# A change to a kernel

A Trainium2 kernel in raw Bass. Each change is traced through the code before it is run; then its result is given, and at the end why.

## The inputs

From the reference program:

~~~python
kernel_name = 'mk_xattn_ffn_d1_seqx_r4_57d4df'
~~~

The reference program's inputs, by name, type and shape:

~~~text
x: float32 [16, 112, 256]
ctx_1024: float32 [16, 375, 256]
mask_BxS2_ik0: int32 [16, 375]
L0_xattn_Wq: float32 [256, 256]
L0_xattn_bq: float32 [256]
L0_xattn_Wk: float32 [256, 256]
L0_xattn_bk: float32 [256]
L0_xattn_Wv: float32 [256, 256]
L0_xattn_bv: float32 [256]
L0_xattn_Wo: float32 [256, 256]
L0_xattn_bo: float32 [256]
L0_ffn_router_w: float32 [256, 8]
L0_ffn_w1: float32 [8, 256, 512]
L0_ffn_w2: float32 [8, 512, 256]
~~~

## The kernel

This version passes the check below. Parts that the changes do not touch are left out, as marked.

~~~python
from contextlib import ExitStack
import concourse.bass as bass
from concourse import mybir
F32 = mybir.dt.float32
F32R = mybir.dt.float32r
I32 = mybir.dt.int32
ALU = mybir.AluOpType
ACT = mybir.ActivationFunctionType
AX = mybir.AxisListType
P = 128
B, S, D = 16, 112, 256
C = 375
# ... lines 13 to 15 left out
KD = D // P
# ... lines 17 to 21 left out
T = B * S
NT = T // P
GB = 4
NG = B // GB
SG = GB * S
TG = 2 * P
# ... lines 28 to 34 stand in the diff
NEG_HI = -1000079360.0
NEG_LO = NEG - NEG_HI
LN_EPS = 1e-5
GATE_EPS = 1e-9
# ... lines 39 to 49 left out
class Batch:
    def __init__(self, i, off):
        self.i, self.off = i, off
        self.par, self.turn, self.n = off % 2, i + off // 2, 2 * i + off
        self.ring, self.lap = off % RINGS, off // RINGS
    def after(self, k):
        return Batch(self.i, self.off + k)
def xattn_moe_kernel(nc, x_rows, x_tiles, ctx_t, mask, wq_t, wk_t, wv_t, wo_t, bq, bk, bv, bo,
                     router_w, w1, w2, out):
    ctx = ExitStack()
    with ctx:
        def sem(name):
            return ctx.enter_context(nc.semaphore(name))
        base = (nc.sbuf_base + 63) // 64 * 64
        cursor = {"at": base, "top": base}
        def sb(name, shape, dt=F32):
            size = 4
            for n in shape[1:]:
                size *= n
            off = cursor["at"]
            cursor["at"] += (size + 63) // 64 * 64
            cursor["top"] = max(cursor["top"], cursor["at"])
            return nc.alloc_sbuf_tensor_at(name, shape, dt, offset=off)
        ident = sb("ident", [P, P])
        th = sb("attn_t_hi", [P, KD, T], F32R)
        tl = sb("attn_t_lo", [P, KD, T], F32R)
        wh = sb("attn_w_hi", [P, 4, KD, D], F32R)
        wl = sb("attn_w_lo", [P, 4, KD, D], F32R)
# ... lines 78 to 80 left out
        bo_b = sb("bo_b", [P, D])
        bq_c = sb("bq_c", [P, KD])
        bk_c = sb("bk_c", [P, KD])
        bv_c = sb("bv_c", [P, KD])
        stats = sb("stats", [P, B, 6])
        moments = sb("moments", [P, B, 2])
        std = sb("std", [P, B])
# ... lines 88 to 97 stand in the diff
        shared = cursor["at"]
        xh = [sb(f"x_t_hi{p}", [P, KD, SG], F32R) for p in range(2)]
        xl = [sb(f"x_t_lo{p}", [P, KD, SG], F32R) for p in range(2)]
        q_end = cursor["at"]
        def expert_buffers(p):
            return (sb(f"w1_hi{p}", [P, KD, F], F32R), sb(f"w1_lo{p}", [P, KD, F], F32R),
                    sb(f"w2_hi{p}", [P, KF, D], F32R), sb(f"w2_lo{p}", [P, KF, D], F32R))
        cursor["at"] = shared
        expert_even = expert_buffers(0)
        cursor["at"] = max(q_end, cursor["at"])
        attn_start = cursor["at"]
# ... lines 109 to 137 left out
        queries_end, cursor["at"] = cursor["at"], xr_at
        ks.append(sb(f"k_stack{RINGS - 1}", [P, HALF, CP], F32R))
        qs.append(sb(f"q_stack{RINGS - 1}", [P, HALF, 2 * S], F32R))
        assert cursor["at"] <= xr_at + 4 * (B * D + KD * SG), "the last ring lies where x and the first q_hi were"
        cursor["at"] = queries_end
        cursor["at"] = attn_start
        x2 = sb("x2", [P, NT, D])
        assert cursor["at"] <= attn_start + 6 * KD * CP * 4, "x2 lies where the context's parts were"
        hidden_at = cursor["at"]
        hf = [sb(f"h_f32{p}", [P, KF, TG]) for p in range(2)]
        hh = [sb(f"h_hi{p}", [P, KF, TG], F32R) for p in range(2)]
        hl = [sb(f"h_lo{p}", [P, KF, TG], F32R) for p in range(2)]
        hidden_end, cursor["at"] = cursor["at"], hidden_at
        is_place = sb("is_place", [P, TOP, NT, P], F32R)
        is_its_block = sb("is_its_block", [P, TOP, NT, NB])
        block_token = sb("block_token", [P, TOP, NT, NB], F32R)
        assert cursor["at"] <= hidden_end, "the lists are made where the hidden rows come"
# ... lines 155 to 160 stand in the diff
        gates = [sb(f"gate{n}", [P, NT, E]) for n in range(7)]
        chosen = sb("chosen_experts", [P, TOP, NT, E])
        of_chosen = sb("of_chosen", [P, TOP, NT, E])
        both = sb("both_experts", [P, NT + 1, E], F32R)
        gcol = [sb(f"gate_col{n}", [P, NT]) for n in range(4)]
        place = sb("place", [P, TOP, NT])
        place_i = sb("place_i", [P, TOP, NT], I32)
        block_i = sb("block_of_i", [P, TOP, NT], I32)
        block_of = sb("block_of", [P, TOP, NT])
        in_block = sb("in_block", [P, TOP, NT])
        weight = sb("weight", [P, TOP, NT])
        weight_hi = sb("weight_hi", [P, TOP, NT], F32R)
        weight_lo = sb("weight_lo", [P, TOP, NT], F32R)
        block_weight = sb("block_weight", [P, TOP, NT, 2, NB], F32R)
        spare = sb("spare", [P, NB])
        token_i = sb("token_of_row", [P, NB], I32)
        row_weight = sb("weight_of_row", [P, NB])
        row_weight_lo = sb("weight_lo_of_row", [P, NB])
        nw = [sb(f"newton{n}", [P, NT]) for n in range(4)]
        st2 = sb("stats2", [P, NT, 6])
        mo2 = sb("moments2", [P, NT, 2])
        rph = sb("router_padded_hi", [P, KD, P], F32R)
        rpl = sb("router_padded_lo", [P, KD, P], F32R)
        logits_t = [sb(f"logits_t{p}", [E, TG]) for p in range(2)]
        zeros = sb("zeros", [P, D])
        ones = sb("ones", [P, P], F32R)
        earlier = sb("earlier", [P, P], F32R)
        block_start = sb("block_start", [P, E, T // TG])
        rows_below = sb("rows_below", [P, E, E])
        step_no = sb("step_no", [1, STEPS, E])
        is_block = sb("is_block", [P, E, T // TG])
# ... lines 192 to 195 left out
        passed = sb("passed", [1, STEPS, E])
        step_expert = sb("step_expert", [1, STEPS])
        expert_of = sb("expert_of_step", [1, STEPS], I32)
        w_raw = w_raw0, (sb("w1_raw1", [P, KD, F]), sb("w2_raw1", [P, KF, D]))
        w1h, w1l, w2h, w2l = zip(expert_even, expert_buffers(1))
        assert cursor["top"] <= nc.sbuf_usable_end, (cursor, nc.sbuf_usable_end)
        ps = ctx.enter_context(nc.psum_tensor("ps", [P, 8, 512], F32))
        mask_scratch = nc.dram_tensor("mask_scratch", [B, 4, CP], F32).ap()
# ... lines 204 to 210 stand in the diff
        q_stacked = [sem(f"q_stacked{p}") for p in range(RINGS)]
        mx_stacked = [sem(f"mx_stacked{p}") for p in range(RINGS)]
        q_written = [sem(f"q_written{p}") for p in range(2)]
        bias_in, vo_bias_in, xr_first_in, xr_rest_in, x2_in, rw_in = (sem(n) for n in (
            "bias_in", "vo_bias_in", "xr_first_in", "xr_rest_in", "x2_in", "rw_in"))
        zeros_set, const_set, ident_set, filled = (sem(n) for n in (
            "zeros_set", "const_set", "ident_set", "filled"))
        wh_ready, wl_ready, rw_ready = (sem(n) for n in (
            "wh_ready", "wl_ready", "rw_ready"))
        ch_ready, cl_ready = (sem(n) for n in ("ch_ready", "cl_ready"))
        keep_in = [sem(f"keep_in{p}") for p in range(2)]
        mask_in, mask_pad, masked_set, mask_rows_ready, mask_written = (sem(n) for n in (
            "mask_in", "mask_pad", "masked_set", "mask_rows_ready", "mask_written"))
        kproj_done, kf_ready, kh_ready, kl_ready = (sem(n) for n in (
            "kproj_done", "kf_ready", "kh_ready", "kl_ready"))
        vproj_done, vx_ready = (sem(n) for n in (
            "vproj_done", "vx_ready"))
        smax_done, max_read, maxt_done, mx_ready = (sem(n) for n in (
            "smax_done", "max_read", "maxt_done", "mx_ready"))
        st_done, pf_ready, pv_done = (sem(n) for n in (
            "st_done", "pf_ready", "pv_done"))
        ot_ready, ott_done, rsum_ready, an_ready, at_done = (sem(n) for n in (
            "ot_ready", "ott_done", "rsum_ready", "an_ready", "at_done"))
        th_ready, tl_ready = (sem(n) for n in (
            "th_ready", "tl_ready"))
        stats_ready, mom_ready, std_ready, rstd_ready, xn_ready = (sem(n) for n in (
            "stats_ready", "mom_ready", "std_ready", "rstd_ready", "xn_ready"))
        xt_done, xh_ready, xl_ready = (sem(n) for n in (
            "xt_done", "xh_ready", "xl_ready"))
        qproj_done, qf_ready, qh_ready, ql_ready = (sem(n) for n in (
            "qproj_done", "qf_ready", "qh_ready", "ql_ready"))
        xb_ready, oproj_done, resid_added, chain_step, xn2_ready = (sem(n) for n in (
            "xb_ready", "oproj_done", "resid_added", "chain_step", "xn2_ready"))
        ft_done, fh_ready, fl_ready, route_done = (sem(n) for n in (
            "ft_done", "fh_ready", "fl_ready", "route_done"))
        pads_set, padded, lt_ready, logits_done = (sem(n) for n in (
            "pads_set", "padded", "lt_ready", "logits_done"))
        logits_read, shifted_ready, gate_exp = (sem(n) for n in (
            "logits_read", "shifted_ready", "gate_exp"))
        h_done, hf_ready, hh_ready, hl_ready, w1h_ready, w1l_ready, w2h_ready, w2l_ready = (sem(n) for n in (
# ... lines 251 to 265 stand in the diff
        block = ctx.enter_context(nc.Block())
        def early(b, n):
            return isinstance(b.n, int) and b.n < n
        def has(b):
            return not isinstance(b.n, int) or 0 <= b.n < B
        def is_step(t):
            return not isinstance(t.n, int) or 0 <= t.n < STEPS
        @block.sync
        def _(sp):
            def load_ctx(b):
                if not early(b, 2):
                    sp.wait_ge(ch_ready, b.n - 1)
                    sp.wait_ge(cl_ready, b.n - 1)
                for k in range(KD):
                    sp.dma_start(c_raw[b.par][:, k, 0:C], ctx_t[k, :, bass.ds(b.n, 1), :]
                                 .rearrange("p a n -> p (a n)")).then_inc(ctx_in[b.par], 16)
            def load_keep(b):
                if not early(b, 2):
                    sp.wait_ge(kf_ready, KD * (b.n - 1))
                sp.dma_start(keep[b.par][:, :], keep_scratch[bass.ds(b.n, 1), :].to_broadcast([P, CP]))\
                    .then_inc(keep_in[b.par], 16)
            def stack_queries(b):
# ... lines 288 to 291 left out
                for a in range(2):
                    row = PARTS * DK * a
                    sp.dma_start(qs[b.ring][row:row + PARTS * DK, :, S * a:S * (a + 1)].bitcast(F32),
                                 q_scratch[a, :, :, S * b.n:S * (b.n + 1)]
                                 .rearrange("c (d q) n -> (c d) q n", q=HALF)).then_inc(q_stacked[b.ring], 16)
                sp.dma_start(ks[b.ring][R_MASK:ROWS, :, :].bitcast(F32),
                             mask_scratch[b.n:b.n + 1, :, :].rearrange("a p n -> p a n")
                             .to_broadcast([4, HALF, CP])).then_inc(q_stacked[b.ring], 16)
            def stack_keys(b):
                for c, src in enumerate((kh, kh, kl)):
                    if c != 1:
                        sp.wait_ge((kh_ready, kl_ready)[c // 2], b.n + 1)
                    for a in range(2):
                        row = DK * (PARTS * a + c)
                        sp.dma_start(ks[b.ring][row:row + DK, :, :].bitcast(F32), src[:, a, :].bitcast(F32))\
                            .then_inc(k_stacked[b.ring], 16)
            def stack_max(b):
                for r in range(2):
                    sp.wait_ge(mx_ready, 2 * b.n + r + 1)
                    sp.dma_start(qs[b.ring][R_MAX + r:R_MAX + r + 1, :, :].bitcast(F32)
                                 .rearrange("p q (a n) -> p (q a) n", a=2), mx[:, r, :].bitcast(F32))\
                        .then_inc(mx_stacked[b.ring], 16)
            def turn(b):
# ... lines 315 to 323 left out
            def load_rows(group, done):
                sp.dma_start(xr[:, group, :], x_rows[group].rearrange("b s d -> s b d")).then_inc(done, 16)
# ... lines 326 to 354 left out
            sp.dma_start(bo_b[:, :], bo.to_broadcast([P, D])).then_inc(vo_bias_in, 16)
# ... lines 356 to 373 left out
                sp.wait_ge(q_written[p], 96 * NG // 2)
            for b in range(B):
                turn(Batch(0, b))
# ... lines 377 to 393 stand in the diff
                if not early(t, 2):
                    sp.wait_ge(low_ready, t.n - 1)
                sp.dma_start(w_raw[t.par][part][:, :, :], w[bass.ds(e, 1), :, :, :].rearrange("a k p n -> p (a k) n"))\
                    .then_inc(arrived[t.par], 16)
# ... lines 398 to 401 left out
            def step(t):
                if is_step(t.after(2)):
                    load_w1(t.after(2))
                if is_step(t.after(1)):
                    load_w2(t.after(1))
            zeroth = Batch(0, 0)
            load_w1(zeroth)
            load_w2(zeroth)
# ... lines 410 to 418 stand in the diff
            for p in range(2):
                last = pool.memset(c_raw[p][:, :, C:CP], 0.0)
            last.then_inc(zeros_set, 1)
# ... lines 422 to 424 left out
            pool.affine_select(out=ident[:, :], in_=ident[:, :], compare_op=ALU.not_equal, fill=1.0, base=0,
                               pattern=[[-1, P]], channel_multiplier=1).then_inc(ident_set, 1)
            pool.wait_ge(ident_set, 2)
            def ctx_low(b):
                pool.wait_ge(ch_ready, b.n + 1)
                pool.tensor_tensor(cl[b.par][:, :, :], c_raw[b.par][:, :, :], ch[b.par][:, :, :].bitcast(F32),
                                   ALU.subtract).then_inc(cl_ready, 1)
            def key_low(b):
                pool.wait_ge(kh_ready, b.n + 1)
                if not early(b, 1):
                    before = b.after(-1)
                    pool.wait_ge(k_stacked[before.ring], 96 * (before.lap + 1))
                pool.tensor_tensor(kl[:, :, :], kf[:, :, :], kh[:, :, :].bitcast(F32), ALU.subtract)\
                    .then_inc(kl_ready, 1)
            def mask_rows():
                pool.wait_ge(mask_in, 16)
                pool.wait_ge(mask_pad, 1)
                pool.tensor_scalar(masked[:, :], m_all[:, :], 0.0, None, ALU.is_equal).then_inc(masked_set, 1)
# ... lines 443 to 478 left out
            query_low(3)
            for p in range(2):
                pool.wait_ge(q_written[p], 96 * NG // 2)
# ... lines 482 to 490 stand in the diff
            def turn(b):
                if has(b.after(2)):
                    key_low(b.after(2))
                if has(b.after(3)):
                    ctx_low(b.after(3))
            for b in range(B + 1):
                turn(Batch(0, b))
# ... lines 498 to 502 left out
            pool.memset(zeros[:, :], 0.0).then_inc(tri_set, 1)
            pool.wait_ge(tri_set, 1)
            pool.affine_select(out=earlier[:, :], in_=ones[:, :].bitcast(F32), compare_op=ALU.is_gt, fill=0.0, base=0,
                               pattern=[[1, P]], channel_multiplier=-1).then_inc(tri_set, 1)
            pool.wait_ge(x2_in, 16)
            pool.wait_ge(vo_bias_in, 16)
            for g in range(NTG):
                pair = slice(2 * g, 2 * g + 2)
                pool.tensor_tensor(x2[:, pair, :], x2[:, pair, :],
                                   bo_b[:, :].rearrange("p (a n) -> p a n", a=1).to_broadcast([P, 2, D]),
                                   ALU.add).then_inc(xb_ready, 1)
            def token_of(t, a):
# ... lines 515 to 542 stand in the diff
                act.wait_ge(aw_in[n], 16)
                act.copy(wh[:, n, :, :], wraw[n]).then_inc(wh_ready, 1)
            def ctx_high(b):
                act.wait_ge(ctx_in[b.par], 32 * (b.turn + 1))
                if early(b, 2):
# ... lines 548 to 550 left out
                act.copy(ch[b.par][:, :, :], c_raw[b.par][:, :, :]).then_inc(ch_ready, 1)
            def key_high(b):
                act.wait_ge(kf_ready, 2 * (b.n + 1))
                if not early(b, 1):
                    before = b.after(-1)
                    act.wait_ge(k_stacked[before.ring], 96 * (before.lap + 1))
                act.copy(kh[:, :, :], kf[:, :, :]).then_inc(kh_ready, 1)
            def values(b, last):
                v = vx[b.par][:, :, :, 0:DK]
# ... lines 560 to 630 left out
            def turn(b):
# ... lines 632 to 666 left out
            def w1_high(t):
                act.wait_ge(w1_in[t.par], 16 * (t.turn + 1))
                if not early(t, 2):
                    act.wait_ge(h_done, t.n - 1)
                act.copy(w1h[t.par][:, :, :], w_raw[t.par][0][:, :, :]).then_inc(w1h_ready, 1)
            def silu(t):
                act.wait_ge(h_done, t.n + 1)
                if not early(t, 2):
                    act.wait_ge(hl_ready, t.n - 1)
                    act.wait_ge(y_done, t.n - 1)
                src = ps[:, 2 * t.par:2 * t.par + 2, :].rearrange("p a (b n) -> p (a b) n", b=2)
                act.activation(hf[t.par][:, :, :], src, ACT.Silu).then_inc(hf_ready, 1)
                act.activation(hh[t.par][:, :, :], src, ACT.Silu).then_inc(hh_ready, 1)
            def w2_high(t):
                act.wait_ge(w2_in[t.par], 16 * (t.turn + 1))
                if not early(t, 2):
                    act.wait_ge(y_done, t.n - 1)
                act.copy(w2h[t.par][:, :, :], w_raw[t.par][1][:, :, :]).then_inc(w2h_ready, 1)
            def step(t):
                if is_step(t.after(1)):
                    w1_high(t.after(1))
                    rows_high(t.after(1))
                if is_step(t):
                    silu(t)
                    w2_high(t)
            def copy_logits_t(g):
# ... lines 693 to 695 left out
                act.copy(logits_t[g % 2][:, :], ps[0:E, BK_LT, 0:TG]).then_inc(lt_ready, 1)
            for g in range(NTG):
                flat_high(g)
                if g >= 1:
                    copy_logits_t(g - 1)
            copy_logits_t(NTG - 1)
            act.wait_ge(shifted_ready, 1)
# ... lines 703 to 708 stand in the diff
                dve.wait_ge(wh_ready, n + 1)
                dve.tensor_tensor(wl[:, n, :, :], wraw[n], wh[:, n, :, :].bitcast(F32), ALU.subtract)\
                    .then_inc(wl_ready, 1)
            def keys(b, t):
                if t == 0:
                    dve.wait_ge(keep_in[b.par], 16 * (b.turn + 1))
                    if not early(b, 1):
                        dve.wait_ge(kl_ready, b.n)
                dve.wait_ge(kproj_done, 2 * b.n + t + 1)
                dve.scalar_tensor_tensor(out=kf[:, t, :], in0=ps[:, BK_KV + t, 0:CP], scalar=bk_c[:, t:t + 1],
                                         in1=keep[b.par][:, :], op0=ALU.add, op1=ALU.mult).then_inc(kf_ready, 1)
            def attn_low(b):
                dve.wait_ge(th_ready, KD * (b.n + 1))
                for k in range(KD):
                    col = slice(S * b.n, S * (b.n + 1))
                    dve.scalar_tensor_tensor(out=tl[:, k, col], in0=ps[:, BK_AT, S * k:S * (k + 1)],
                                             scalar=bv_c[:, k:k + 1], in1=th[:, k, col].bitcast(F32),
                                             op0=ALU.add, op1=ALU.subtract).then_inc(tl_ready, 1)
# ... lines 727 to 733 left out
            def max_rows(b):
                dve.wait_ge(maxt_done, b.n + 1)
                if not early(b, 1):
                    before = b.after(-1)
                    dve.wait_ge(mx_stacked[before.ring], 32 * (before.lap + 1))
# ... lines 739 to 742 left out
            def normalise(b):
# ... lines 744 to 750 left out
                dve.tensor_tensor(ah[:, :].rearrange("p (a q d) -> p q a d", a=2, q=HALF), o[:, :, :, 0:DK],
                                  rsum[:, :].rearrange("p (q a b) -> p q a b", a=2, b=1)
                                  .to_broadcast([S, HALF, 2, DK]), ALU.mult).then_inc(an_ready, 1)
# ... lines 754 to 765 left out
            def normalise_x(g):
# ... lines 767 to 770 left out
                for b in range(GB * g, GB * (g + 1)):
                    dve.tensor_scalar(xr[:, b, :], xr[:, b, :], moments[0:S, b, 0:1], rstd[0:S, b:b + 1],
                                      ALU.subtract, ALU.mult).then_inc(xn_ready, 1)
# ... lines 774 to 777 left out
            def queries(g):
                for t in range(KD):
# ... lines 780 to 782 left out
                    dve.tensor_scalar(qf[:, t, :], ps[:, (2, BK_OUT)[t], 0:SG], bq_c[:, t:t + 1], DK ** -0.5,
                                      ALU.add, ALU.mult).then_inc(qf_ready, 1)
# ... lines 785 to 818 left out
            def turn(b):
# ... lines 820 to 835 left out
            def step(ins):
                n_steps[0] += 1
                ins.then_inc(chain_step, 1)
                dve.wait_ge(chain_step, n_steps[0])
            def residual(g):
                dve.wait_ge(oproj_done, g + 1)
                dve.wait_ge(xb_ready, g + 1)
                dve.tensor_tensor(x2[:, 2 * g:2 * g + 2, :], ps[:, g, :].rearrange("p (n d) -> p n d", n=2),
                                  x2[:, 2 * g:2 * g + 2, :], ALU.add).then_inc(resid_added, 1)
                if g >= 1:
                    row_stats(g - 1)
            def row_stats(g):
                dve.wait_ge(resid_added, g + 1)
# ... lines 849 to 887 left out
            def find_first():
                dve.wait_ge(logits_done, NTG)
# ... lines 890 to 907 left out
            def place_rows():
# ... lines 909 to 913 left out
                step(dve.tensor_tensor(blocks_to[:, :, :], blocks[:, :].rearrange("p (a e) -> p a e", a=1)
                                       .to_broadcast([P, E, E]), rows_below[:, :, :], ALU.mult))
                step(dve.tensor_reduce(first_row[:, :], blocks_to[:, :, :], AX.X, ALU.add))
                step(dve.tensor_tensor(t0[:, :, :], ps[:, BK_RANK, 0:NT * E].rearrange("p (n e) -> p n e", n=NT),
                                       first_row[:, :].rearrange("p (a e) -> p a e", a=1).to_broadcast([P, NT, E]),
                                       ALU.add))
                step(dve.tensor_tensor(of_chosen[:, :, :, :], each_choice(t0), chosen[:, :, :, :], ALU.mult))
                step(dve.tensor_reduce(place[:, :, :], of_chosen[:, :, :, :], AX.X, ALU.add))
# ... lines 922 to 924 left out
                step(dve.scalar_tensor_tensor(out=in_block[:, :, :], in0=block_of[:, :, :], scalar=-float(P),
                                              in1=place[:, :, :], op0=ALU.mult, op1=ALU.add))
            def by_block(src):
                return src[:, :, :].rearrange("p c (n a) -> p c n a", a=1).to_broadcast([P, TOP, NT, NB])
            def token_blocks():
                dve.wait_ge(numbers_set, 2)
                step(dve.tensor_tensor(is_its_block[:, :, :, :], by_block(block_of),
# ... lines 932 to 938 stand in the diff
                dve.tensor_tensor(is_place[:, c, tiles, :],
# ... lines 940 to 949 stand in the diff
                step(dve.scalar_tensor_tensor(out=spare[:, :], in0=listed, scalar=0.0, in1=spare_no,
                                              op0=ALU.is_equal, op1=ALU.mult))
                dve.scalar_tensor_tensor(out=token_i[:, :], in0=listed, scalar=-1.0, in1=spare[:, :],
                                         op0=ALU.add, op1=ALU.add).then_inc(list_ready, 1)
            def list_weights():
                dve.wait_ge(weights_listed, 1)
                step(dve.tensor_copy(row_weight_lo[:, :], ps[:, BK_WEIGHT, NB:2 * NB]))
                step(dve.tensor_tensor(row_weight[:, :], ps[:, BK_WEIGHT, 0:NB], row_weight_lo[:, :], ALU.add))
            def plan_steps():
                step(dve.scalar_tensor_tensor(out=block_end[:, :], in0=first_row[:, :], scalar=1.0 / TG, in1=blocks[:, :],
                                              op0=ALU.mult, op1=ALU.add))
                step(dve.tensor_tensor(passed[:, :, :], block_end[0:1, :].rearrange("p (a e) -> p a e", a=1)
                                       .to_broadcast([1, STEPS, E]), step_no[:, :, :], ALU.is_le))
                step(dve.tensor_reduce(step_expert[:, :], passed[:, :, :], AX.X, ALU.add))
                step(dve.tensor_scalar(step_expert[:, :], step_expert[:, :], float(E - 1), None, ALU.min))
                dve.tensor_copy(expert_of[:, :], step_expert[:, :]).then_inc(table_ready, 1)
            def weigh():
                dve.wait_ge(gate_exp, 1)
                step(dve.tensor_reduce(c0[:, :], expd[:, :, :], AX.X, ALU.add))
                step(dve.reciprocal(c1[:, :], c0[:, :]))
                step(dve.tensor_tensor(t0[:, :, :], expd[:, :, :], wide2(c1), ALU.mult))
                step(dve.tensor_tensor(t1[:, :, :], t0[:, :, :], both[:, 0:NT, :].bitcast(F32), ALU.mult))
                step(dve.tensor_reduce(c2[:, :], t1[:, :, :], AX.X, ALU.add))
# ... lines 973 to 975 left out
                step(dve.tensor_tensor(of_chosen[:, :, :, :], each_choice(cw), chosen[:, :, :, :], ALU.mult))
                step(dve.tensor_reduce(weight[:, :, :], of_chosen[:, :, :, :], AX.X, ALU.add))
                step(dve.tensor_copy(weight_hi[:, :, :], weight[:, :, :]))
                step(dve.tensor_tensor(weight_lo[:, :, :], weight[:, :, :], weight_hi[:, :, :].bitcast(F32), ALU.subtract))
            def rows_low(t):
                dve.wait_ge(rh_ready, t.n + 1)
                dve.tensor_tensor(fl[t.par][:, :, :], ps[:, BK_T + t.par, :].rearrange("p (k n) -> p k n", k=KD),
                                  fh[t.par][:, :, :].bitcast(F32), ALU.subtract).then_inc(rl_ready, 1)
            def split_low(t, raw, high, low, ready, done):
                dve.wait_ge(ready, t.n + 1)
                dve.tensor_tensor(low[t.par][:, :, :], raw[:, :, :], high[t.par][:, :, :].bitcast(F32),
                                  ALU.subtract).then_inc(done, 1)
            def h_low(t):
                dve.wait_ge(hh_ready, t.n + 1)
                dve.tensor_tensor(hl[t.par][:, :, :], hf[t.par][:, :, :], hh[t.par][:, :, :].bitcast(F32),
                                  ALU.subtract).then_inc(hl_ready, 1)
            def weigh_y(t):
                if early(t, 1):
# ... lines 994 to 1000 stand in the diff
            def expert_step(t):
                after = t.after(1)
                if is_step(after):
                    split_low(after, w_raw[after.par][0], w1h, w1l, w1h_ready, w1l_ready)
# ... lines 1005 to 1007 left out
                if is_step(t):
                    h_low(t)
                    split_low(t, w_raw[t.par][1], w2h, w2l, w2h_ready, w2l_ready)
            for b in range(T // TG):
                dve.memset(block_start[:, :, b:b + 1], float(TG * b))
            for e in range(E):
                if e:
                    dve.memset(rows_below[:, e, 0:e], float(TG))
                dve.memset(rows_below[:, e, e:E], 0.0)
            for n in range(STEPS):
# ... lines 1018 to 1029 left out
            for g in range(NTG):
                flat_low(g)
                if g + 2 < NTG:
# ... lines 1033 to 1041 left out
            places_in_block(1, 0)
            places_in_block(1, 1)
            weight_blocks(0)
            list_tokens()
# ... lines 1046 to 1051 stand in the diff
                for n, (lhs, rhs) in enumerate(terms):
                    last = pe.matmul(o, lhs, rhs, start=n == 0, stop=n == len(terms) - 1)
                return last
            def project_keys(b, t):
                if t == 0:
                    pe.wait_ge(ch_ready, b.n + 1)
                    pe.wait_ge(cl_ready, b.n + 1)
                    if early(b, 4):
# ... lines 1060 to 1063 left out
                elif not early(b, 4):
                    pe.wait_ge(an_ready, b.n - 3)
                m = slice(t * P, (t + 1) * P)
                product(ps[:, BK_KV + t, 0:CP],
                        [(w[:, 0, k, m], c[b.par][:, k, :]) for k in range(KD)
# ... lines 1069 to 1083 left out
            def head_scores(b, turns):
                for s in turns:
                    if s == 0:
                        pe.wait_ge(q_stacked[b.ring], 48 * (b.lap + 1))
                        pe.wait_ge(k_stacked[b.ring], 96 * (b.lap + 1))
# ... lines 1089 to 1095 left out
                    pe.matmul(ps[0:S, BK_MAX + a, 0:CP], qs[b.ring][0:R_MAX, q, S * a:S * (a + 1)],
                              ks[b.ring][0:R_MAX, q, :], start=True, stop=True).then_inc(smax_done, 1)
# ... lines 1098 to 1100 left out
            def quad_scores(b, j):
                if j == 0:
                    pe.wait_ge(mx_stacked[b.ring], 32 * (b.lap + 1))
# ... lines 1104 to 1139 left out
            def turn(b):
# ... lines 1141 to 1147 left out
                def outputs(of, j):
# ... lines 1149 to 1262 left out
            def rank():
# ... lines 1264 to 1268 left out
                for n in range(NT):
                    last = pe.matmul(ps[:, BK_RANK, (n + 1) * E:wide].rearrange("p (n e) -> p n e", e=E), ones[:, :],
                                     both[:, n:n + 1, :].to_broadcast([P, NT - n, E]), start=False, stop=n == NT - 1)
                last.then_inc(ranked, 1)
            def list_rows():
                pe.wait_ge(token_blocks_ready, 1)
                tiles = [(c, n) for c in range(TOP) for n in range(NT)]
                for c, n in tiles:
                    if n % HALF_NT == 0:
                        pe.wait_ge(places_ready, TOP * c + n // HALF_NT + 1)
# ... lines 1279 to 1286 stand in the diff
                last.then_inc(weights_listed, 1)
            def rows_transpose(t):
                pe.wait_ge(rows_in[t.ring], 32 * (t.lap + 1))
                if not early(t, 2):
                    pe.wait_ge(rl_ready, t.n - 1)
                for k in range(KD):
                    for a in range(2):
                        last = pe.transpose(ps[:, BK_T + t.par, TG * k + P * a:TG * k + P * (a + 1)],
                                            rows[t.ring][:, a, k * P:(k + 1) * P], ident[:, :])
                last.then_inc(rt_done, 1)
            def hidden(t):
                pe.wait_ge(rl_ready, t.n + 1)
                pe.wait_ge(w1l_ready, t.n + 1)
                if not early(t, 2):
                    pe.wait_ge(hh_ready, t.n - 1)
                for f in range(KF):
                    c = slice(f * P, (f + 1) * P)
                    last = product(ps[:, 2 * t.par + f // 2, TG * (f % 2):TG * (f % 2 + 1)],
# ... lines 1305 to 1307 left out
            def expert_out(t):
                pe.wait_ge(hl_ready, t.n + 1)
                pe.wait_ge(w2l_ready, t.n + 1)
                if not early(t, 2):
                    pe.wait_ge(y_copied, 2 * (t.n - 1))
# ... lines 1313 to 1317 left out
                last.then_inc(y_done, 1)
            def step(t):
                if is_step(t):
                    hidden(t)
                if is_step(t.after(1)):
                    rows_transpose(t.after(1))
                if is_step(t.after(-1)):
                    expert_out(t.after(-1))
# ... lines 1326 to 1381 left out
~~~

## The check

Each version is built for the chip and then run in the instruction-level simulator with its race detector on. The run must end, and the outputs must be finite and agree with the reference within bounds. A version can fail by a data race, a semaphore race, a deadlock, NaN or inf, wrong values, a read of memory that it has not written, or a refusal by the build. The simulator fills memory that was never written with NaN and refuses most reads of bytes that still belong to an earlier tile.

## Change 1, to the kernel above

~~~diff
--- before.py
+++ after.py
@@ -28,7 +28,7 @@
 NTG = T // TG
 TOP = 2
 STEPS = T * TOP // TG + E - 1
-TP = T + TG
+TP = TOP * T + TG
 NB = 2 * STEPS
 HALF_NT = NT // 2
 NEG = -1.0e9
@@ -88,10 +88,10 @@
         rstd = sb("rstd", [P, B])
         pos = sb("gate_pos", [P, NT, E])
         eps_c = sb("eps_c", [P, 1])
-        numbers_i = sb("numbers_i", [P, P + 2 * NB + NT], I32)
-        numbers = sb("numbers", [P, P + 2 * NB + NT])
+        numbers_i = sb("numbers_i", [P, P + 2 * NB + TOP * NT], I32)
+        numbers = sb("numbers", [P, P + 2 * NB + TOP * NT])
         place_no, block_no = numbers[:, 0:P], numbers[:, P:P + NB]
-        token_no, spare_no = numbers[:, P + NB:P + NB + NT], numbers[:, P + NB + NT:P + 2 * NB + NT]
+        spare_no, token_no = numbers[:, P + NB:P + 2 * NB], numbers[:, P + 2 * NB:P + 2 * NB + TOP * NT]
         w_raw0 = sb("w1_raw0", [P, KD, F]), sb("w2_raw0", [P, KF, D])
         wraw = [w_raw0[0][:, 0:2, 0:256], w_raw0[0][:, 0:2, 256:512],
                 w_raw0[1][:, 0:2, :], w_raw0[1][:, 2:4, :]]
@@ -155,6 +155,10 @@
         cursor["at"] = hidden_end
         fh = [sb(f"flat_t_hi{p}", [P, KD, TG], F32R) for p in range(2)]
         fl = [sb(f"flat_t_lo{p}", [P, KD, TG], F32R) for p in range(2)]
+        flat_end, cursor["at"] = cursor["at"], hidden_at
+        chosen_y = sb("chosen_y", [P, NTG, TOP, 2, D])
+        assert cursor["at"] <= flat_end, "the tokens' outputs come where the hidden rows were"
+        cursor["at"] = flat_end
         rows = [sb(f"rows{p}", [P, 2, D]) for p in range(RINGS)]
         yo = [sb(f"y_out{p}", [P, 2, D]) for p in range(2)]
         xn2 = sb("xn2", [P, NT, D])
@@ -204,7 +208,7 @@
         keep_scratch = nc.dram_tensor("keep_scratch", [B, CP], F32).ap()
         q_scratch = nc.dram_tensor("q_scratch", [KD, PARTS, P, T], F32).ap()
         xn_rows = nc.dram_tensor("xn_rows", [TP, D], F32).ap()
-        total = nc.dram_tensor("total", [TP, D], F32).ap()
+        y_rows = nc.dram_tensor("y_rows", [TP, D], F32).ap()
         aw_in = [sem(f"aw_in{n}") for n in range(4)]
         ctx_in = [sem(f"ctx_in{p}") for p in range(2)]
         k_stacked = [sem(f"k_stacked{p}") for p in range(RINGS)]
@@ -251,15 +255,17 @@
             "h_done", "hf_ready", "hh_ready", "hl_ready", "w1h_ready", "w1l_ready", "w2h_ready", "w2l_ready"))
         consts_set, tri_set, both_ready, ranked, table_ready = (sem(n) for n in (
             "consts_set", "tri_set", "both_ready", "ranked", "table_ready"))
-        numbers_set, xn_written, total_written = (sem(n) for n in (
-            "numbers_set", "xn_written", "total_written"))
+        numbers_set, xn_written = (sem(n) for n in (
+            "numbers_set", "xn_written"))
         token_blocks_ready, weight_blocks_ready, places_ready = (sem(n) for n in (
             "token_blocks_ready", "weight_blocks_ready", "places_ready"))
         tokens_listed, weights_listed, list_ready = (sem(n) for n in (
             "tokens_listed", "weights_listed", "list_ready"))
         rt_done, rh_ready, rl_ready = (sem(n) for n in ("rt_done", "rh_ready", "rl_ready"))
-        y_done, y_copied, y_added, out_written = (sem(n) for n in (
-            "y_done", "y_copied", "y_added", "out_written"))
+        y_done, y_copied, pair_added, out_written = (sem(n) for n in (
+            "y_done", "y_copied", "pair_added", "out_written"))
+        y_stored = [sem(f"y_stored{p}") for p in range(2)]
+        chosen_in = [sem(f"chosen_in{g}") for g in range(NTG)]
         rows_in = [sem(f"rows_in{p}") for p in range(RINGS)]
         w1_in = [sem(f"w1_in{p}") for p in range(2)]
         w2_in = [sem(f"w2_in{p}") for p in range(2)]
@@ -377,17 +383,14 @@
             sp.wait_ge(vproj_done, 2 * B)
             sp.dma_start(x2[:, :, :], x_tiles.rearrange("n p d -> p n d")).then_inc(x2_in, 16)
             sp.wait_ge(tri_set, 1)
-            for rows_of, done in ((xn_rows, xn_written), (total, total_written)):
-                sp.dma_start(rows_of[T:TP, :].rearrange("(p n) d -> p n d", n=2),
-                             zeros[:, :].rearrange("p (a d) -> p a d", a=1).to_broadcast([P, 2, D])).then_inc(done, 16)
-            def token_rows(rows_of, g):
-                return rows_of[g * TG:(g + 1) * TG, :].rearrange("(n p) d -> p n d", p=P)
-            for g in range(NTG):
-                sp.wait_ge(resid_added, g + 1)
-                sp.dma_start(token_rows(total, g), x2[:, 2 * g:2 * g + 2, :]).then_inc(total_written, 16)
+            sp.dma_start(xn_rows[TOP * T:TP, :].rearrange("(p n) d -> p n d", n=2),
+                         zeros[:, :].rearrange("p (a d) -> p a d", a=1).to_broadcast([P, 2, D])).then_inc(xn_written, 16)
+            def pair_rows(rows_of, c, g):
+                return rows_of[c * T + g * TG:c * T + (g + 1) * TG, :].rearrange("(n p) d -> p n d", p=P)
             for g in range(NTG):
                 sp.wait_ge(xn2_ready, g + 1)
-                sp.dma_start(token_rows(xn_rows, g), xn2[:, 2 * g:2 * g + 2, :]).then_inc(xn_written, 16)
+                for c in range(TOP):
+                    sp.dma_start(pair_rows(xn_rows, c, g), xn2[:, 2 * g:2 * g + 2, :]).then_inc(xn_written, 16)
             sp.wait_ge(table_ready, 1)
             def load_w(t, part, w, low_ready, arrived):
                 e = sp.value_load(expert_of[0:1, t.n:t.n + 1], min_val=0, max_val=E - 1)
@@ -410,9 +413,12 @@
             load_w1(zeroth.after(1))
             for n in range(STEPS - 1):
                 step(Batch(0, n))
-            sp.wait_ge(y_added, 16 * 2 * STEPS)
-            sp.dma_start(out, total[0:T, :].rearrange("(n p) d -> n p d", p=P)).then_inc(out_written, 16)
-            sp.wait_ge(out_written, 16)
+            for p in range(2):
+                sp.wait_ge(y_stored[p], 32 * ((STEPS + 1 - p) // 2))
+            for g in range(NTG):
+                for c in range(TOP):
+                    sp.dma_start(chosen_y[:, g, c, :, :], pair_rows(y_rows, c, g)).then_inc(chosen_in[g], 16)
+            sp.wait_ge(out_written, 16 * NTG)
         @block.gpsimd
         def _(pool):
             pool.memset(m_all[:, C:CP], 0).then_inc(mask_pad, 1)
@@ -482,9 +488,8 @@
             fill(range(6, N_FILLS))
             pool.iota(numbers_i[:, 0:P], pattern=[[1, P]], base=0, channel_multiplier=0)
             pool.iota(numbers_i[:, P:P + NB], pattern=[[1, NB]], base=0, channel_multiplier=0)
-            pool.iota(numbers_i[:, P + NB:P + NB + NT], pattern=[[P, NT]], base=1, channel_multiplier=1)
-            pool.iota(numbers_i[:, P + NB + NT:P + 2 * NB + NT], pattern=[[0, STEPS], [P, 2]], base=T + 1,
-                      channel_multiplier=1)\
+            pool.iota(numbers_i[:, P + NB:P + 2 * NB], pattern=[[0, STEPS], [P, 2]], base=TOP * T + 1, channel_multiplier=1)
+            pool.iota(numbers_i[:, P + 2 * NB:P + 2 * NB + TOP * NT], pattern=[[P, TOP * NT]], base=1, channel_multiplier=1)\
                 .then_inc(numbers_set, 1)
             pool.wait_ge(numbers_set, 1)
             pool.tensor_copy(numbers[:, :], numbers_i[:, :]).then_inc(numbers_set, 1)
@@ -515,28 +520,23 @@
                 return bass.IndirectOffsetOnAxis(ap=token_i[:, 2 * t.n + a:2 * t.n + a + 1], axis=0)
             def gather_rows(t):
                 if early(t, 1):
-                    pool.wait_ge(xn_written, 16 * (NTG + 1))
+                    pool.wait_ge(xn_written, 16 * (TOP * NTG + 1))
                     pool.wait_ge(list_ready, 1)
                 if not early(t, RINGS):
                     pool.wait_ge(rt_done, t.n - RINGS + 1)
                 for a in range(2):
                     pool.indirect_dma_start(rows[t.ring][:, a, :], None, xn_rows, token_of(t, a))\
                         .then_inc(rows_in[t.ring], 16)
-            def add_rows(t):
+            def store_rows(t):
                 pool.wait_ge(y_copied, 2 * (t.n + 1))
-                if early(t, 1):
-                    pool.wait_ge(total_written, 16 * (NTG + 1))
-                else:
-                    pool.wait_ge(y_added, 16 * 2 * t.n)
                 for a in range(2):
-                    pool.indirect_dma_start(total, token_of(t, a), yo[t.par][:, a, :], None, compute_op=ALU.add)\
-                        .then_inc(y_added, 16)
+                    pool.indirect_dma_start(y_rows, token_of(t, a), yo[t.par][:, a, :], None).then_inc(y_stored[t.par], 16)
             for n in range(-RINGS, STEPS + 1):
                 t = Batch(0, n)
                 if is_step(t.after(RINGS)):
                     gather_rows(t.after(RINGS))
                 if is_step(t.after(-1)):
-                    add_rows(t.after(-1))
+                    store_rows(t.after(-1))
         @block.scalar
         def _(act):
             def attn_weight(n):
@@ -703,6 +703,10 @@
             act.activation(gates[2][:, :, :], gates[1][:, :, :], ACT.Exp).then_inc(gate_exp, 1)
             for n in range(-1, STEPS):
                 step(Batch(0, n))
+            for g in range(NTG):
+                act.wait_ge(pair_added, TOP * (g + 1))
+                act.dma_start(out[2 * g:2 * g + 2].rearrange("n p d -> p n d"), x2[:, 2 * g:2 * g + 2, :])\
+                    .then_inc(out_written, 16)
         @block.vector
         def _(dve):
             def attn_weight_low(n):
@@ -932,7 +936,7 @@
                                        block_no.rearrange("p (c n a) -> p c n a", c=1, n=1)
                                        .to_broadcast([P, TOP, NT, NB]), ALU.is_equal))
                 dve.tensor_tensor(block_token[:, :, :, :], is_its_block[:, :, :, :],
-                                  token_no.rearrange("p (c n a) -> p c n a", c=1, a=1)
+                                  token_no.rearrange("p (c n a) -> p c n a", c=TOP, a=1)
                                   .to_broadcast([P, TOP, NT, NB]), ALU.mult).then_inc(token_blocks_ready, 1)
             def places_in_block(c, half):
                 tiles = slice(HALF_NT * half, HALF_NT * (half + 1))
@@ -940,10 +944,11 @@
                                   in_block[:, c, tiles].rearrange("p (n a) -> p n a", a=1).to_broadcast([P, HALF_NT, P]),
                                   place_no.rearrange("p (n a) -> p n a", n=1).to_broadcast([P, HALF_NT, P]),
                                   ALU.is_equal).then_inc(places_ready, 1)
-            def weight_blocks(part):
-                dve.tensor_tensor(block_weight[:, :, :, part, :], is_its_block[:, :, :, :],
-                                  by_block((weight_hi, weight_lo)[part]).bitcast(F32), ALU.mult)\
-                    .then_inc(weight_blocks_ready, 1)
+            def weight_blocks(c):
+                for part, w in enumerate((weight_hi, weight_lo)):
+                    dve.tensor_tensor(block_weight[:, c, :, part, :], is_its_block[:, c, :, :],
+                                      w[:, c, :].rearrange("p (n a) -> p n a", a=1).to_broadcast([P, NT, NB]).bitcast(F32),
+                                      ALU.mult).then_inc(weight_blocks_ready, 1)
             def list_tokens():
                 dve.wait_ge(tokens_listed, 1)
                 listed = ps[:, BK_TOKEN, 0:NB]
@@ -994,7 +999,7 @@
                     list_weights()
                 dve.wait_ge(y_done, t.n + 1)
                 if not early(t, 2):
-                    dve.wait_ge(y_added, 16 * 2 * (t.n - 1))
+                    dve.wait_ge(y_stored[t.par], 32 * t.turn)
                 for a in range(2):
                     dve.tensor_scalar(yo[t.par][:, a, :], ps[:, BK_Y + t.par, D * a:D * (a + 1)],
                                       row_weight[:, 2 * t.n + a:2 * t.n + a + 1], None, ALU.mult).then_inc(y_copied, 1)
@@ -1046,6 +1051,13 @@
             weight_blocks(1)
             for n in range(-1, STEPS + 1):
                 expert_step(Batch(0, n))
+            for g in range(NTG):
+                dve.wait_ge(chosen_in[g], 16 * TOP)
+                pair = x2[:, 2 * g:2 * g + 2, :]
+                for c in range(TOP):
+                    if c:
+                        dve.wait_ge(pair_added, TOP * g + c)
+                    dve.tensor_tensor(pair, pair, chosen_y[:, g, c, :, :], ALU.add).then_inc(pair_added, 1)
         @block.tensor
         def _(pe):
             def product(o, terms):
@@ -1279,8 +1291,9 @@
                     last = pe.matmul(ps[:, BK_TOKEN, 0:NB], is_place[:, c, n, :], block_token[:, c, n, :],
                                      start=(c, n) == tiles[0], stop=(c, n) == tiles[-1])
                 last.then_inc(tokens_listed, 1)
-                pe.wait_ge(weight_blocks_ready, 2)
                 for c, n in tiles:
+                    if n == 0:
+                        pe.wait_ge(weight_blocks_ready, 2 * (c + 1))
                     last = pe.matmul(ps[:, BK_WEIGHT, 0:2 * NB], is_place[:, c, n, :],
                                      block_weight[:, c, n, :, :].rearrange("p a b -> p (a b)"),
                                      start=(c, n) == tiles[0], stop=(c, n) == tiles[-1])
~~~

### Trace

1. The diff, in order.
   - TP grows from T+TG to TOP\*T+TG. `numbers` gains NT columns, and `spare_no` and `token_no` swap places.
   - `chosen_y` is overlaid at `hidden_at`. `total` becomes `y_rows`.
   - `total_written` and `y_added` go; `pair_added`, `y_stored[2]` and `chosen_in[7]` come.
   - SP writes `xn_rows` twice per group, no longer stores x2, and at the end loads `chosen_y`.
   - The iotas change. `add_rows`, a serial accumulate, becomes `store_rows`, a plain scatter.
   - ACT stores `out` from x2. `token_no` is viewed with c=TOP, and `weight_blocks` runs per choice.
   - `weigh_y` waits on `y_stored`. DVE adds the pairs into x2. PE waits for weight blocks per choice.

2. Sizes. T=16\*112=1792, NT=14, TG=256, NTG=7 and TOP=2, so TP=3584+256=3840. E's line is left out; STEPS=14+E-1 and NB=2\*STEPS. The spare iota has STEPS\*2=NB columns at P+NB. The token iota has 28 columns at P+2NB. Both fit the declared width and the slices that name them.

3. Are the numbers right? Token value = 1+p+128\*(14c+n). For c=0, n=0, p=0 it is 1; for c=1, n=0 it is 1793; the last is 3584. After the -1 in `list_tokens` this is row c\*T+128n+p, which `pair_rows` reads with "(n p) d -> p n d". The value passes through `block_token`, which is F32R. Could values above 2048 lose their low bit? `NEG_HI = -1000079360.0` equals -3815\*2^18, and 3815 is an odd 12-bit number, so the constant of the passing code implies 12 significant bits. Every integer to 4095 is then held, and 3584 is safe. Spare numbers reach 3840 but stay in F32 on VectorE.

4. `xn_rows`. One zero DMA to rows 3584..3839 and 14 group DMAs give 16\*15=240, and `gather_rows` waits for 16\*(TOP\*NTG+1)=240. All increments are needed, so the shared semaphore is unambiguous. Rows 0..3583 are covered by xn2, stored once for each choice, before any gather.

5. `chosen_y` overlay. Size 7\*2\*2\*256\*4=28672 B. With F=512 and KF=4 (from the `wraw` slices), six hidden buffers at 4096 B give 24576 and four flat buffers at 2048 B give 8192, 32768 in all. The assertion holds and `rows` is untouched. Could the DMA overwrite live hidden or flat bytes? SP waits for all `y_stored`; those follow `y_copied`, then `y_done`, then `hl_ready` and PE's reads of the last step. The chain closes it.

6. `y_stored` counts. Step 2 (par 0, turn 1) waits 32, exactly step 0's two scatters. Step 3 waits 32 on the other semaphore. Step 10 waits 160, from steps 0, 2, 4, 6 and 8. At the end p=0 waits 32\*((STEPS+1)//2) and p=1 waits 32\*(STEPS//2), the exact totals. Step t+2's scatter waits for `y_copied`, which follows the wait on step t's scatter, so increments of two waits do not mix. The rewrite of `yo` is guarded too.

7. Weight blocks. c=0 yields two increments and c=1 two more; PE waits 2 before (0,0) and 4 before (1,0). Each output is [P,14,NB] and both inputs broadcast to that. `weigh` makes both weight_hi and weight_lo; its call line is left out. PE's list of tiles and its start and stop flags are unchanged.

8. Final addition. g=0: c=0 increments to 1, c=1 waits 1 and increments to 2, and ACT waits 2. g=3: c=1 waits 7 and ACT waits 8. g=6: ACT waits 14. `chosen_in[g]` waits 32 for its two DMAs. Seven output DMAs meet the wait of 112. x2 holds the residual; the earlier store of x2 is gone and x2's readers precede the gathers. Output shapes [P,2,D] agree, and the DMA touches SBUF and DRAM only.

9. Are all rows of `y_rows` written before SP reads them? Each (c, token) has one place and one token number, so 3584 real rows are scattered once each. SP waits for every scatter. No unwritten row is read, since `pair_rows` stops at 3584.

10. What of the unlisted rows? `listed` is 0 there, and `spare_no` is built with step 0 over STEPS: `pattern=[[0, STEPS], [P, 2]], base=TOP * T + 1`. A pad at (t, a, p) therefore targets row 3584+128a+p, whatever t is. Within one step, a=0 takes 3584..3711 and a=1 takes 3712..3839, distinct. Between steps the rows repeat.

11. What orders step t's scatter after step t-1's? The removed `pool.wait_ge(y_added, 16 * 2 * t.n)` did. Now pool waits only `y_copied >= 2*(t+1)`. That count follows DVE's wait on `y_stored[t.par]` at 32\*turn, which covers t-2, t-4 and so on. For t=4 it covers 0 and 2, not 3. The Trainium skill's page "DMA: Bandwidth & Descriptors" states that DMAs of one queue or engine do not finish their writes in order, and that only the completion semaphore orders them. Steps t-1 and t are unordered.

12. Do two neighbouring steps both have pads at one (a, p)? Steps in use number the sum of ceil(count/256) over experts; the allowance 14+E-1 is the worst case. Unused steps lie at the tail and are all pads. With E=8 as an example and counts near 448, 16 steps are used of 21, so steps 16..20 are all pads. Steps 19 and 20 then both write 3584..3839 with no order. Adjacent experts with fewer than 256 rows collide as well. The weights there are 0, so the bytes agree and nobody reads them; the values cannot fail, but two unordered writes to the same DRAM bytes remain.

13. Weighing. Indices, counts, overlay and output path close. The one open fault is the write-write overlap on the spare rows between neighbouring steps. It is met if the detector follows indirect destinations; in the passing code, a=0 and a=1 of one step were unordered but on distinct rows, consistent with tracking by actual address. Whether E makes two neighbouring padded steps rests on a line left out, though it is very likely. The forecast is a data race, with real doubt over detection.

Verdict before the run: it fails with a data race (chance of passing: 42 in 100).

### Result

The version failed with a data race.

~~~text
RaceCondition: Single-core race (core 0)
WRITE(y_rows) without proper synchronization with prior op WRITE(y_rows) that updates y_stored0 to 272, but this WRITE only waited on y_stored0 >= 256. Both are SDMA packets (numbered per (queue, engine) ring, over the whole run, in the order their producers registered them): prior is packet #74 on SWDGE queue 0 (qPoolDynamic) engine 8; current is packet #76 on SWDGE queue 0 (qPoolDynamic) engine 8: same ring (engine 8), but no packet from #74 up to (not including) #76 carries DMB or WB, and a bit on the later packet itself orders nothing before it. Remedy: DMB or WB on the earlier packet (or  [cut]
Prior Instruction I-1689 :  PL DMACopy out=[dt.float32@y_rows_set:[[256, 3840], [1, 256]]] in=[dt.float32@y_out0_133_set:[[512, 128], [1, 256]], dt.int32@token_of_row_160_set+32:[[42, 128], [1, 1]], R[Pool_last_index_1687]] queue=qPoolDynamic mode=Copy oob_is_err=True cce_op=AluOpType.bypass single_packet=False ant_dge_precooked=False  update:S[y_stored0]+=16
Current Instruction I-1696 :  PL DMACopy out=[dt.float32@y_rows_set:[[256, 3840], [1, 256]]] in=[dt.float32@y_out1_134_set:[[512, 128], [1, 256]], dt.int32@token_of_row_160_set+34:[[42, 128], [1, 1]], R[Pool_last_index_1694]] queue=qPoolDynamic mode=Copy oob_is_err=True cce_op=AluOpType.bypass single_packet=False ant_dge_precooked=False  update:S[y_stored1]+=16
~~~

## Trying a fix

Trace steps 10 to 12 found it: columns 32 and 34 of `token_i` are steps 16 and 17, a=0, both on spare rows. Count 272 is step 16's first scatter; only 256 was waited for. Neighbouring steps need separate spare rows, which keeps their scatters free.

~~~diff
--- before.py
+++ after.py
@@ -29,5 +29,5 @@
 TOP = 2
 STEPS = T * TOP // TG + E - 1
-TP = TOP * T + TG
+TP = TOP * T + 2 * TG
 NB = 2 * STEPS
 HALF_NT = NT // 2
@@ -384,6 +384,6 @@
             sp.dma_start(x2[:, :, :], x_tiles.rearrange("n p d -> p n d")).then_inc(x2_in, 16)
             sp.wait_ge(tri_set, 1)
-            sp.dma_start(xn_rows[TOP * T:TP, :].rearrange("(p n) d -> p n d", n=2),
-                         zeros[:, :].rearrange("p (a d) -> p a d", a=1).to_broadcast([P, 2, D])).then_inc(xn_written, 16)
+            sp.dma_start(xn_rows[TOP * T:TP, :].rearrange("(p n) d -> p n d", n=4),
+                         zeros[:, :].rearrange("p (a d) -> p a d", a=1).to_broadcast([P, 4, D])).then_inc(xn_written, 16)
             def pair_rows(rows_of, c, g):
                 return rows_of[c * T + g * TG:c * T + (g + 1) * TG, :].rearrange("(n p) d -> p n d", p=P)
@@ -489,5 +489,9 @@
             pool.iota(numbers_i[:, 0:P], pattern=[[1, P]], base=0, channel_multiplier=0)
             pool.iota(numbers_i[:, P:P + NB], pattern=[[1, NB]], base=0, channel_multiplier=0)
-            pool.iota(numbers_i[:, P + NB:P + 2 * NB], pattern=[[0, STEPS], [P, 2]], base=TOP * T + 1, channel_multiplier=1)
+            pool.iota(numbers_i[:, P + NB:P + NB + 4 * (STEPS // 2)], pattern=[[0, STEPS // 2], [P, 4]],
+                      base=TOP * T + 1, channel_multiplier=1)
+            if STEPS % 2:
+                pool.iota(numbers_i[:, P + 2 * NB - 2:P + 2 * NB], pattern=[[P, 2]], base=TOP * T + 1,
+                          channel_multiplier=1)
             pool.iota(numbers_i[:, P + 2 * NB:P + 2 * NB + TOP * NT], pattern=[[P, TOP * NT]], base=1, channel_multiplier=1)\
                 .then_inc(numbers_set, 1)
~~~

Even steps now pad into rows 3584 to 3839 and odd steps into 3840 to 4095. Steps t and t-2 share rows, but `y_copied` follows DVE's wait on `y_stored[t.par]`, so they are ordered. TP is 4096, the single zero DMA covers all 512 spare rows, and the count 240 stays. The iotas fill 40 and 2 columns. The main risk is a second fault in the final additions, which this run did not reach. Chance of passing: 87 in 100.

The patched version passed the check.

The run confirms that separate spare rows for even and odd steps remove the race, and that the final additions pass; the patched version was not run on a chip. It cures the fault and adds no wait. It gives up 256 more rows in `xn_rows` and in `y_rows`, and leans on the same-parity wait in `weigh_y`. A wait in `store_rows` for the previous step's `y_stored` would also order the writes, at the cost of their overlap.

## Why change 1 failed

The rule comes from the message, and the Trainium skill's page "DMA: Bandwidth & Descriptors" agrees: being on one queue and engine does not order two writes. The message also names a barrier (DMB or WB) on the earlier packet of the ring; without one, and with no drain between them, they need a completion wait or different bytes. Before the change, `pool.wait_ge(y_added, 16 * 2 * t.n)` kept these scatters in series.

On a chip (not run) the outputs would not be harmed by this pair: `pair_rows` reads `y_rows` only up to row 3583, so whichever pad write lands is unread. That both steps hold pads at common p is likely, since the message prints no row numbers.

The trace in hindsight. The forecast was right. Steps 10 and 11 decided it: pads independent of t, and the removed serial wait with only the same-parity wait left. Step 12 picked "Steps 19 and 20" as its example; the reported pair is 16 and 17, where the tail of its example begins. Nothing printed shows whether step 16 is all pads or the last step in use with some pads; the fault needs only pads at a common place in both.

Step 12 took E=8 as an example, since that line is left out. The message prints 42 columns for `token_of_row`, which is NB, so STEPS=21 and E=8. The counts near 448 remain a guess. Step 13's doubt over detection is settled: the checker flags this overlap, and it passes the patched version, whose scatters are still unordered between neighbouring steps, so it very likely follows the actual rows. Step 3's width for F32R is inferred from a constant; the patched version's pass supports it.

To carry over. When a serial accumulate becomes unordered scatters, work out the destination rows of the padding entries too, and check whether two scatters in flight can share one, even if nobody reads those rows.
